# Fewer TensorE semaphore increments in the projection, expert and state-space phases of the fused SSM and MoE layer, with every wait rescaled

A Trainium2 kernel in raw Bass, reviewed for correctness before it was run.

## The reference

~~~python
import numpy as np
import jax
import jax.numpy as jnp
def _softmax(x, axis=-1):
    return jax.nn.softmax(x, axis=axis)
def _gelu(x):
    return jax.nn.gelu(x, approximate=True)
def _silu(x):
    return jax.nn.silu(x)
def _sigmoid(x):
    return jax.nn.sigmoid(x)
def _layernorm(x, axis=-1, eps=1e-05):
    m = jnp.mean(x, axis=axis, keepdims=True)
    v = jnp.var(x, axis=axis, keepdims=True)
    return (x - m) / jnp.sqrt(v + eps)
def _scatter_add(tgt, idx, src, axis=0):
    return tgt.at[idx].add(src)
def _segment_sum(src, seg, n):
    return jax.ops.segment_sum(src, seg, n)
kernel_name = 'mk_prb_d1_jaxref_r8_9cd6d6'
def setup_inputs(seed: int=0):
    np.random.seed(seed)
    _w = jnp.asarray
    def _L0_attn_setup():
        import jax, jax.numpy as jnp
        import numpy as np
        D_MODEL = 128
        HIDDEN = 256
        D_STATE = 16
        KERN = 3
        BATCH = 2
        SEQ = 256
        def _layernorm(x, g, b, eps=1e-05):
            m = jnp.mean(x, axis=-1, keepdims=True)
            v = jnp.var(x, axis=-1, keepdims=True)
            return (x - m) * jax.lax.rsqrt(v + eps) * g + b
        key = jax.random.key(seed)
        ks = jax.random.split(key, 10)
        w_scale = 0.02
        return {'x': jax.random.normal(ks[0], (BATCH, SEQ, D_MODEL), jnp.float32), 'W_x': jax.random.normal(ks[1], (HIDDEN, D_MODEL), jnp.float32) * w_scale, 'b_x': jnp.zeros((HIDDEN,), jnp.float32), 'W_g': jax.random.normal(ks[2], (HIDDEN, D_MODEL), jnp.float32) * w_scale, 'b_g': jnp.zeros((HIDDEN,), jnp.float32), 'conv_w': jax.random.normal(ks[3], (HIDDEN, 1, KERN), jnp.float32) * 0.3, 'conv_b': jnp.zeros((HIDDEN,), jnp.float32), 'A_raw': jax.random.normal(ks[4], (HIDDEN, D_STATE), jnp.float32), 'B_ssm': jax.random.normal(ks[5], (HIDDEN, D_STATE), jnp.float32), 'C_ssm': jax.random.normal(ks[6], (HIDDEN, D_STATE), jnp.float32), 'W_dt': jax.random.normal(ks[7], (HIDDEN, D_MODEL), jnp.float32) * w_scale, 'b_dt': jnp.zeros((HIDDEN,), jnp.float32), 'W_out': jax.random.normal(ks[8], (D_MODEL, HIDDEN), jnp.float32) * w_scale, 'b_out': jnp.zeros((D_MODEL,), jnp.float32), 'ln_g': jnp.ones((D_MODEL,), jnp.float32), 'ln_b': jnp.zeros((D_MODEL,), jnp.float32)}
    _L0_attn_in = _L0_attn_setup()
    def _L0_ffn_setup():
        import jax, jax.numpy as jnp
        import numpy as np
        HIDDEN = 128
        NUM_EXPERTS = 8
        TOP_K = 2
        B, S = (2, 256)
        key = jax.random.key(seed)
        k1, k2, k3, k4, k5 = jax.random.split(key, 5)
        d, dff, E = (HIDDEN, 4 * HIDDEN, NUM_EXPERTS)
        x = jax.random.normal(k1, (B, S, d), dtype=jnp.float32)
        W1 = jax.random.normal(k2, (E, d, dff), dtype=jnp.float32) * (1.0 / np.sqrt(d))
        b1 = jax.random.normal(k3, (E, dff), dtype=jnp.float32) * 0.01
        W2 = jax.random.normal(k4, (E, dff, d), dtype=jnp.float32) * (1.0 / np.sqrt(dff))
        b2 = jax.random.normal(k5, (E, d), dtype=jnp.float32) * 0.01
        return {'x': x, 'W1': W1, 'b1': b1, 'W2': W2, 'b2': b2}
    _L0_ffn_in = _L0_ffn_setup()
    _d = {'L0_attn_x': _L0_attn_in['x'], 'L0_attn_W_x': _L0_attn_in['W_x'], 'L0_attn_b_x': _L0_attn_in['b_x'], 'L0_attn_W_g': _L0_attn_in['W_g'], 'L0_attn_b_g': _L0_attn_in['b_g'], 'L0_attn_conv_w': _L0_attn_in['conv_w'], 'L0_attn_conv_b': _L0_attn_in['conv_b'], 'L0_attn_A_raw': _L0_attn_in['A_raw'], 'L0_attn_B_ssm': _L0_attn_in['B_ssm'], 'L0_attn_C_ssm': _L0_attn_in['C_ssm'], 'L0_attn_W_dt': _L0_attn_in['W_dt'], 'L0_attn_b_dt': _L0_attn_in['b_dt'], 'L0_attn_W_out': _L0_attn_in['W_out'], 'L0_attn_b_out': _L0_attn_in['b_out'], 'L0_attn_ln_g': _L0_attn_in['ln_g'], 'L0_attn_ln_b': _L0_attn_in['ln_b'], 'L0_ffn_W1': _L0_ffn_in['W1'], 'L0_ffn_b1': _L0_ffn_in['b1'], 'L0_ffn_W2': _L0_ffn_in['W2'], 'L0_ffn_b2': _L0_ffn_in['b2']}
    _x0 = _d['L0_attn_x']
    _d['L0_attn_x'] = jax.random.normal(jax.random.fold_in(jax.random.key(seed), 1), (32, 256, 128), dtype=_x0.dtype)
    del _x0
    return _d
def reference(L0_attn_x, L0_attn_W_x, L0_attn_b_x, L0_attn_W_g, L0_attn_b_g, L0_attn_conv_w, L0_attn_conv_b, L0_attn_A_raw, L0_attn_B_ssm, L0_attn_C_ssm, L0_attn_W_dt, L0_attn_b_dt, L0_attn_W_out, L0_attn_b_out, L0_attn_ln_g, L0_attn_ln_b, L0_ffn_W1, L0_ffn_b1, L0_ffn_W2, L0_ffn_b2):
    def _L0_attn_ref(x, W_x, b_x, W_g, b_g, conv_w, conv_b, A_raw, B_ssm, C_ssm, W_dt, b_dt, W_out, b_out, ln_g, ln_b):
        import jax, jax.numpy as jnp
        import numpy as np
        D_MODEL = 128
        HIDDEN = 256
        D_STATE = 16
        KERN = 3
        BATCH = 2
        SEQ = 256
        def _layernorm(x, g, b, eps=1e-05):
            m = jnp.mean(x, axis=-1, keepdims=True)
            v = jnp.var(x, axis=-1, keepdims=True)
            return (x - m) * jax.lax.rsqrt(v + eps) * g + b
        u = jnp.einsum('bld,hd->blh', x, W_x) + b_x
        g = jax.nn.sigmoid(jnp.einsum('bld,hd->blh', x, W_g) + b_g)
        pad = conv_w.shape[-1] // 2
        h = jax.lax.conv_general_dilated(jnp.transpose(u, (0, 2, 1)), conv_w, window_strides=(1,), padding=[(pad, pad)], feature_group_count=conv_w.shape[0], dimension_numbers=('NCH', 'OIH', 'NCH')) + conv_b[None, :, None]
        h = jnp.transpose(h, (0, 2, 1))
        u = u * g + h * (1.0 - g)
        dt = jax.nn.softplus(jnp.einsum('bld,hd->blh', x, W_dt) + b_dt).mean(axis=(0, 1))
        dt = jnp.clip(dt, 0.001, 2.0)
        A = -jax.nn.softplus(A_raw)
        A_d = jnp.exp(A * dt[:, None])
        B_d = (A_d - 1.0) / (A + 1e-06) * B_ssm
        Bsz, L, H = u.shape
        S = A_d.shape[1]
        def step(carry, u_t):
            new = A_d[None] * carry + B_d[None] * u_t[:, :, None]
            y_t = jnp.einsum('bhs,hs->bh', new, C_ssm)
            return (new, y_t)
        init = jnp.zeros((Bsz, H, S), dtype=u.dtype)
        _, ys = jax.lax.scan(step, init, jnp.transpose(u, (1, 0, 2)))
        y = jnp.transpose(ys, (1, 0, 2))
        out = jnp.einsum('blh,dh->bld', y, W_out) + b_out
        return _layernorm(x + out, ln_g, ln_b)
    def _L0_ffn_ref(x, W1, b1, W2, b2):
        import jax, jax.numpy as jnp
        import numpy as np
        HIDDEN = 128
        NUM_EXPERTS = 8
        TOP_K = 2
        B, S = (2, 256)
        Bm, Sm, d = x.shape
        E = W1.shape[0]
        x_flat = x.reshape(-1, d)
        h = jnp.mod(x_flat[:, :TOP_K].sum(axis=1).astype(jnp.int32), E)
        sel = jnp.stack([h, jnp.mod(h + 1, E)], axis=1)
        def step(acc, params):
            e, W1e, b1e, W2e, b2e = params
            w = jnp.any(sel == e, axis=1).astype(x.dtype) / TOP_K
            y = jnp.maximum(x_flat @ W1e + b1e, 0.0) @ W2e + b2e
            return (acc + w[:, None] * y, None)
        init = jnp.zeros_like(x_flat)
        out_flat, _ = jax.lax.scan(step, init, (jnp.arange(E), W1, b1, W2, b2))
        return out_flat.reshape(Bm, Sm, d)
    x = L0_attn_x
    xn = _layernorm(x, axis=-1)
    x = x + _L0_attn_ref(xn, L0_attn_W_x, L0_attn_b_x, L0_attn_W_g, L0_attn_b_g, L0_attn_conv_w, L0_attn_conv_b, L0_attn_A_raw, L0_attn_B_ssm, L0_attn_C_ssm, L0_attn_W_dt, L0_attn_b_dt, L0_attn_W_out, L0_attn_b_out, L0_attn_ln_g, L0_attn_ln_b) + _L0_ffn_ref(xn, L0_ffn_W1, L0_ffn_b1, L0_ffn_W2, L0_ffn_b2)
    return x
_drawn_inputs = setup_inputs
def setup_inputs(seed=0):
    import zlib
    import numpy as np
    out = dict(_drawn_inputs(seed))
    spreads = {'L0_attn_b_x': (0.0, 0.1),
     'L0_attn_b_g': (0.0, 0.8),
     'L0_attn_conv_b': (0.0, 0.1),
     'L0_attn_b_dt': (0.0, 2.0),
     'L0_attn_b_out': (0.0, 0.1),
     'L0_attn_ln_g': (1.0, 0.2),
     'L0_attn_ln_b': (0.0, 0.1)}
    factors = {'L0_attn_W_g': 5.976, 'L0_attn_W_dt': 64.0, 'L0_ffn_b1': 23.194, 'L0_ffn_b2': 8.0}
    for name, (base, spread) in spreads.items():
        noise = np.random.default_rng([zlib.crc32(name.encode()), seed]).standard_normal(out[name].shape)
        drawn = base * np.exp(spread * noise) if base else spread * noise
        out[name] = jnp.asarray(drawn.astype(out[name].dtype))
    for name, factor in factors.items():
        out[name] = (out[name] * factor).astype(out[name].dtype)
    return out
~~~

## The kernel before

This version passed the check below.

Parts that the change does not touch are left out, as marked.

~~~python
from contextlib import ExitStack
import concourse.bass as bass
from concourse import mybir
ALU = mybir.AluOpType
ACT = mybir.ActivationFunctionType
AX_X = mybir.AxisListType.X
F32 = mybir.dt.float32
F32R = mybir.dt.float32r
BF16 = mybir.dt.bfloat16
I32 = mybir.dt.int32
U32 = mybir.dt.uint32
P = 128
Q = 32
NQ = P // Q
FT = 256
EPS = 1e-5
SOFT = 20.0
DT_MIN, DT_MAX = 0.001, 2.0
ROUND = 12582912.0
def ssm_moe_layer(nc, x, W_x, b_x, W_g, b_g, conv_w, conv_b, A_raw, B_ssm, C_ssm, W_dt, b_dt,
                  W_out, b_out, ln_g, ln_b, W1, b1, W2, b2, out):
    B, L, D = x.shape
    H, S = A_raw.shape
    E, _, DFF = W1.shape
    assert D == P and H % P == 0 and DFF % P == 0 and L % P == 0
    NTOK = B * L
    NT = NTOK // P
    HB = H // P
    KB = DFF // P
    NC = L // Q
    BC = B * NC
    CH = 512
    NCH = NTOK // CH
    TPC = CH // P
    NG = P // NQ
    NPAIR = HB * NG // 2
    PPB = NG // 2
    MAXT = (NTOK + E * (FT - 1)) // FT
    ROWS = (MAXT + 3) * FT
    PIECES = [0, NT // 8, NT // 2, NT]
    QT = len(PIECES) - 1
    NACT = [6, 12, 23]
    XT8 = NT // 8
    GB = 4
    NGATE = B // GB
    FH = FT // P
    CUT = [0, 4, 6, 8, 10, 12, 14, 16]
    NF = len(CUT) - 1
    NYP = 8
    NLOW = 4
    with ExitStack() as ctx:
        def sb(name, shape, dt=F32):
            return ctx.enter_context(nc.sbuf_tensor(name, shape, dt))
        def sem(name):
            return ctx.enter_context(nc.semaphore(name))
        xs_dram = nc.dram_tensor("sorted_tokens", [ROWS, D], F32).ap()
        ys_dram = nc.dram_tensor("sorted_outputs", [ROWS, D], F32).ap()
        xn_dram = nc.dram_tensor("normalised_tokens", [NTOK, D], F32).ap()
        RA = sb("RA", [P, NTOK])
        RB = sb("RB", [P, HB, NTOK])
        RC = sb("RC", [P, HB, NTOK])
        XN = RA[:, :].rearrange("p (t d) -> p t d", d=D)
        UT = [RA[:, :].rearrange("p (g c) -> p g c", g=NG), RC[:, 0, :].rearrange("p (g c) -> p g c", g=NG)]
        YT = [RC[:, 1, :], RA[:, :]]
        INTRA = RB[:, 0, 0:NTOK // 2].rearrange("p (g m) -> p g m", m=2 * Q)
        NGRP = HB * NG
        INJ = RB[:, 1, 0:NGRP * NQ * S].rearrange("p (g m) -> p g m", m=NQ * S)
        READ = RB[:, 1, NGRP * NQ * S:NGRP * NQ * S + NPAIR * P].rearrange("p (r m) -> p r m", m=P)
        RR = sb("RR", [P, 7 * CH], F32R)
        NSLOT = 4
# ... lines 71 to 73 left out
        needr = sb("needr", [1, MAXT + 3], I32)
        xh = [RR[:, s * CH:(s + 1) * CH] for s in range(2)]
        xl = [RR[:, (2 + s) * CH:(3 + s) * CH] for s in range(2)]
        PW = RR[:, 4 * CH:4 * CH + 2 * 3 * HB * P].rearrange("p (v j m) -> p v j m", v=2, m=P)
        W1h = [RR[:, o * DFF:(o + 1) * DFF] for o in (0, 1, 4)]
        W1l = [RR[:, o * DFF:(o + 1) * DFF] for o in (2, 3, 5)]
        XT = sb("XT", [P, 2 * FT], F32R)
        XTX = sb("XTX", [P, 4 * FT])
        XTF, XSIN = XTX[:, 0:2 * FT], XTX[:, 2 * FT:4 * FT]
        NTT = MAXT + 3
        TEXP = 26
        assert TEXP < NTOK // FT
        AR = sb("AR", [P, 11 * CH])
        ZERO = AR[:, 0:2 * CH]
        mb = [AR[:, (2 + s) * CH:(3 + s) * CH] for s in range(2)]
        eb = [AR[:, (4 + s) * CH:(5 + s) * CH] for s in range(2)]
        junk = AR[:, 6 * CH:7 * CH]
        W2S = [AR[:, s * DFF:(s + 1) * DFF].rearrange("p (k d) -> p k d", k=KB) for s in range(3)]
        RAWX = sb("RAWX", [P, DFF])
        W1RAW = [AR[:, 3 * CH:4 * CH], AR[:, 9 * CH:10 * CH], AR[:, 10 * CH:11 * CH], RAWX[:, :]]
# ... lines 94 to 97 left out
        HID = [AR[:, (4 + 2 * n) * CH:(6 + 2 * n) * CH].rearrange("p (k t) -> p k t", k=KB) for n in range(2)]
        YSB = AR[:, 8 * CH:9 * CH]
        TG = AR[:, 9 * CH:11 * CH]
        identity = sb("identity", [P, P])
        vrows = sb("vrows", [8 + E * KB, P])
        VC = sb("VC", [P, 8 + E * KB])
        bx, bg, bdt, cb = (VC[:, 2 * n:2 * n + 2] for n in range(4))
        B1C = VC[:, 8:8 + E * KB].rearrange("p (e k) -> p e k", e=E)
        cw = sb("cw", [P, HB, 3])
        cwn = sb("cwn", [P, HB, 3])
# ... lines 108 to 137 left out
        cmask = sb("cmask", [P, B * NC], BF16)
        A32 = sb("A32", [P, NPAIR])
        AP2 = sb("AP2", [P, 2, NPAIR])
        half4 = sb("half4", [P, 2, NQ])
        half = sb("half", [P, 2])
# ... lines 143 to 146 left out
        VG = (1, 3, 11, 12, 13, 15)
# ... lines 148 to 152 left out
        o = [0]
        def carve(region, n, dt=F32):
            a = region[:, o[0]:o[0] + n]
            o[0] += n
            return a if dt == F32 else a.bitcast(dt)
        RC1 = RC[:, 1, :]
        WRAW = carve(RC1, (3 * HB + HB) * D).rearrange("p (j d) -> p j d", d=D)
        WT = carve(RC1, 3 * HB * P)
        WOP = carve(RC1, HB * P).rearrange("p (b h) -> p b h", b=HB)
        ST = carve(RC1, NT * 6).rearrange("p (t k) -> p t k", k=6)
# ... lines 163 to 165 left out
        OH = carve(RC1, E * NT // 2, BF16)
        PI = carve(RC1, E * NT)
        PA = carve(RC1, E * NT)
        ONE = carve(RC1, E * NT)
        NUL = carve(RC1, P // 2, BF16)
        ONEB = carve(RC1, P // 2, BF16)
# ... lines 172 to 177 left out
        EX = carve(RC1, NS2).rearrange("p (b s j) -> p b s j", b=HB, s=S)
        ER = carve(RC1, HB * S * Q).rearrange("p (b s j) -> p b s j", b=HB, s=S)
        KP = carve(RC1, HB * (2 * Q - 1)).rearrange("p (b j) -> p b j", b=HB)
        TA = carve(RC1, HB * (Q + 1) * Q)
        TB = carve(RC1, HB * (Q + 1) * Q)
        D0 = [AR[:, 0:2 * BC], RAWX[:, :]]
        SX = [AR[:, 2 * (n + 1) * BC:2 * (n + 2) * BC] for n in range(2)]
        NDUO = NPAIR // 2
        DPB = PPB // 2
        TB8 = 8
        NB8 = NT // TB8
        TC = TB8 * D
        def batch(region, k):
            return region[:, k * TC:(k + 1) * TC].rearrange("p (t d) -> p t d", d=D)
        NAR = NB8 // 2
        GA = [batch(AR[:, 3 * CH:], n) for n in range(NAR)] + [batch(RB[:, 0, NTOK // 2:], n) for n in range(NB8 - NAR)]
        TH = NTOK // 4
        VV = [batch(RB[:, 1, o4:], k) for o4 in (0, 2 * TH, TH, 3 * TH) for k in range(2)]
        assert NB8 == 8 and NG * P == NTOK // 2 and NG * NQ * S == NTOK // 4 and PPB * P == NTOK // 4
        PS = ctx.enter_context(nc.psum_tensor("PS", [P, 8, 512], F32))
        ps = [PS[:, n, :] for n in range(8)]
        XB = [batch(RC[:, 1, :], NB8 - NAR + n) for n in range(NAR - 1)] + [batch(XTX[:, :], 0)] + [batch(RB[:, 0, :], n) for n in range(NB8 - NAR)]
# ... lines 200 to 244 left out
        s_iot = sem("tile_numbers_ready")
        s_need = sem("blocks_needed_ready")
        s_needr = sem("blocks_needed_in_a_row")
        s_xt = [sem(f"chunk_transposed_{s}") for s in range(2)]
        s_hi = [sem(f"chunk_high_ready_{s}") for s in range(2)]
        s_lo = [sem(f"chunk_low_ready_{s}") for s in range(2)]
        s_pr = [[sem(f"projected_{n}_{hb}") for hb in range(HB)] for n in ("dt", "u", "g")]
        s_min = [sem(f"clamped_ready_{hb}") for hb in range(HB)]
        s_sumx = sem("x_summed")
        s_sumv = sem("dt_input_summed")
        s_sumr = sem("dt_input_sum_read")
        s_ue = [sem(f"u_stored_{hb}") for hb in range(HB)]
        s_ge = [sem(f"z_stored_{hb}") for hb in range(HB)]
# ... lines 258 to 273 left out
        s_xlo = sem("sorted_tile_low_ready")
        s_m1 = [sem(f"expert_{n}_hidden") for n in "ab"]
        s_re = [sem(f"expert_{n}_relu") for n in "ab"]
        s_m2 = sem("expert_output_summed")
        s_ysb = sem("expert_output_in_sbuf")
        s_yad = sem("expert_bias_added")
        s_yst = sem("expert_output_stored")
        s_inj = sem("injection_ready")
        s_d0 = sem("decay_row_ready")
        s_scan = sem("states_ready")
        s_yps = sem("pair_output_ready")
        s_yev = sem("pair_output_in_sbuf")
        s_ytr = sem("y_piece_transposed")
        s_gat = [sem(f"expert_outputs_gathered_{n}") for n in range(NB8)]
        s_xr = [sem(f"x_reloaded_{n}") for n in range(NB8)]
        s_po = sem("projection_out_ready")
        s_sq = sem("last_squares_summed_scalar")
# ... lines 291 to 297 left out
        xn_v = xn_dram.rearrange("(t p) d -> p t d", p=P)
        xs_v = xs_dram.rearrange("(t k b) (q a) -> q t b k a", k=FT // Q, b=Q, q=NQ)
        ys_v = ys_dram.rearrange("(t h p) d -> t p h d", h=FH, p=P)
        xs_z = xs_dram.rearrange("(p r) d -> p (r d)", p=P)
        ZR = 2 * CH // D
        XSR = ROWS // P
        NZ = -(-XSR // ZR)
        YR = (ROWS - NTOK) // P
        NY = -(-YR // ZR)
        small = [(vrows[0:2, :], b_x.rearrange("(b p) -> b p", p=P)), (vrows[2:4, :], b_g.rearrange("(b p) -> b p", p=P)),
                 (vrows[4:6, :], b_dt.rearrange("(b p) -> b p", p=P)), (vrows[6:8, :], conv_b.rearrange("(b p) -> b p", p=P)),
                 (vrows[8:8 + E * KB, :], b1.rearrange("e (k p) -> (e k) p", p=P)),
                 (cw[:, :, :], conv_w.rearrange("(b p) o k -> p b (o k)", p=P)),
                 (Araw[:, :, :], A_raw.rearrange("(b p) s -> p b s", p=P)),
# ... lines 312 to 317 left out
        NSMALL = len(small)
        def slot(i):
            return bass.ds((i & 1) * FT, FT)
        def tile_of(region, i):
            return region[:, slot(i)].rearrange("p (h d) -> p h d", h=FH)
        def gate_cols(n):
            return slice(n * GB * L, (n + 1) * GB * L)
# ... lines 325 to 330 left out
        def _(sp):
# ... lines 332 to 334 left out
            for dst, src in small:
                sp.dma_start(dst, src, allow_slow_non_contiguous=True).then_inc(s_small, 16)
            sp.wait_ge(s_zero, 1)
            for n in range(NZ):
# ... lines 339 to 361 left out
            sp.wait_ge(s_need, 1)
            sp.dma_start(needr[:, :], need[0:MAXT + 3, 0:1], allow_slow_non_contiguous=True).then_inc(s_needr, 16)
            for c in range(6, 12):
                store_xn(c)
# ... lines 366 to 368 left out
            def load_tile(t):
                for q in range(NQ):
                    part = xs_v[q][t] if isinstance(t, int) else xs_v[q][bass.ds(t, 1)].rearrange("o b k a -> b (o k) a")
                    sp.dma_start(XSIN[Q * q:Q * q + Q, slot(t)].rearrange("p (k a) -> p k a", a=Q), part).then_inc(s_xs, 16)
            wait_rows(slice(0, 1))
            load_tile(0)
# ... lines 375 to 445 left out
            sp.wait_ge(s_tt, bounds[E] + 3)
            sp.sem_inc(s_xs, 16 * NQ * (NTT - NTOK // FT - 3))
            sp.wait_ge(s_m2, bounds[E])
            sp.sem_inc(s_step2, 1)
            sp.wait_ge(s_yst, bounds[E] * 16 + 32)
            sp.sem_inc(s_step2, 1)
            sp.wait_ge(s_mat, 1)
            for n in range(NAR - 1):
                load_x(n)
            sp.wait_ge(s_tt, NTT)
            load_x(NAR - 1)
            sp.wait_ge(s_yps, PPB)
            sp.wait_ge(s_xnd, 16 * NCH)
            for n in range(NAR):
                load_xn(n)
            sp.wait_ge(s_yps, NPAIR)
            for n in range(NAR, NB8):
                load_xn(n)
            for n in range(NAR, NB8):
                load_x(n)
            for n in range(NB8 - 1):
                sp.wait_ge(s_fo, n + 1)
# ... lines 468 to 475 left out
        def _(pool):
            nc.gpsimd.memset(ZERO, 0.0).then_inc(s_zero, 1)
            nc.gpsimd.iota(jv[:, :], [[1, Q + 1]], base=0, channel_multiplier=0,
                           allow_small_or_imprecise_dtypes=True).then_inc(s_jv, 1)
            nc.gpsimd.iota(jr[:, :], [[-1, Q]], base=Q - 1, channel_multiplier=0,
                           allow_small_or_imprecise_dtypes=True).then_inc(s_jv, 1)
            nc.gpsimd.memset(identity[:, :], 0.0).then_inc(s_const, 1)
            nc.gpsimd.memset(NUL, 0.0).then_inc(s_const, 1)
# ... lines 484 to 489 left out
            nc.gpsimd.affine_select(out=cmask[:, :].rearrange("p (b c) -> p b c", c=NC),
                                    in_=cmask[:, :].rearrange("p (b c) -> p b c", c=NC), compare_op=ALU.is_gt,
                                    fill=0.0, base=0, pattern=[[0, B], [1, NC]], channel_multiplier=0).then_inc(s_const, 1)
            for dst, pattern, base, step in ((tile1, [[0, 1]], 1, 1), (tile256, [[0, 1]], FT, FT), (e64, [[NT, E]], 0, 0)):
                nc.gpsimd.iota(dst, pattern, base=base, channel_multiplier=step, allow_small_or_imprecise_dtypes=True
                               ).then_inc(s_iot, 1)
            pool.wait_ge(s_wraw, 64)
# ... lines 497 to 499 left out
            for q in range(QT):
                pool.wait_ge(s_nmr, q + 1)
                for t in range(PIECES[q], PIECES[q + 1] - NACT[q]):
                    if q == QT - 2 and t == PIECES[q] + 8:
                        pool.wait_ge(s_wr, 2)
                        pool.wait_ge(s_wh, 2)
                        nc.gpsimd.tensor_tensor(PW[:, 1, :, :].rearrange("p j m -> p (j m)"), WT,
                                                PW[:, 0, :, :].rearrange("p j m -> p (j m)").bitcast(F32), ALU.subtract).then_inc(s_wl, 1)
                    ins = nc.gpsimd.tensor_scalar(XN[:, t, :], XN[:, t, :], mean[:, t:t + 1], rstd[:, t:t + 1],
                                                  ALU.subtract, ALU.mult)
# ... lines 510 to 541 left out
            def low_part(i):
                pool.wait_ge(s_xtr, i + 1)
                nc.gpsimd.tensor_tensor(XT[:, FT:2 * FT], XTF[:, slot(i)], XT[:, 0:FT].bitcast(F32), ALU.subtract
                                        ).then_inc(s_xlo, 1)
            for g in range(E):
                if 1 <= g < E - 1:
                    k = g + 2
                    pool.wait_ge(s_wph, k - 2)
                    nc.gpsimd.tensor_tensor(W1l[k % 3], W1RAW[raw_slot(k)], W1h[k % 3].bitcast(F32), ALU.subtract
                                            ).then_inc(s_wps, 1)
                if g >= 1:
# ... lines 553 to 566 left out
            pool.wait_ge(s_tt, total + 3)
            pool.sem_inc(s_xlo, NTT - NTOK // FT)
            pool.wait_ge(s_yst, total * 16 + 32)
            pool.sem_inc(s_step, 1)
            pool.wait_ge(s_mat, 1)
            early = 6 * NPAIR // 5
            for n in range(NB8):
                for t in range(TB8):
                    k = n * TB8 + t
                    if 3 <= k < early:
                        pool.wait_ge(s_yps, 5 * k // 6 - 1)
                    elif k >= early + 4:
                        pool.wait_ge(s_po, (k - early) // 2 - 1)
                    nc.gpsimd.indirect_dma_start(out=GA[n][:, t, :], out_offset=None, in_=ys_dram,
                                                 in_offset=bass.IndirectOffsetOnAxis(
                                                     ap=posi[:, n * TB8 + t:n * TB8 + t + 1], axis=0),
                                                 compute_op=ALU.bypass).then_inc(s_gat[n], 16)
        @block.scalar
        def _(act):
# ... lines 586 to 594 left out
                nc.scalar.activation(lt[5][:, c], lt[1][:, c], ACT.Ln, bias=epst).then_inc(s_act, 1)
                act.wait_ge(s_act, q + 1)
                nc.scalar.activation(rstd[:, c], lt[5][:, c], ACT.Exp, scale=-0.5).then_inc(s_lny, 1)
            def high(s, i):
                act.wait_ge(s_xt[s], i + 1)
                if not isinstance(i, int) or i:
                    act.wait_ge(s_pr[2][HB - 1], i * 2 + (s - 1))
                nc.scalar.activation(xh[s], ps[s], ACT.Copy, accum_out=sumx[:, bass.ds(i * 2 + s, 1)]).then_inc(s_hi[s], 1)
            def normalise(q):
                act.wait_ge(s_nmr, q + 1)
                for t in range(PIECES[q + 1] - NACT[q], PIECES[q + 1]):
                    if t == NT - NACT[QT - 1]:
                        high(0, 0)
# ... lines 608 to 611 left out
            def weights():
                act.wait_ge(s_wt, 4 * HB)
                PWH = PW[:, 0, :, :].rearrange("p j m -> p (j m)")
# ... lines 615 to 619 left out
            for q in range(QT):
                quarter(q)
                if q == QT - 1:
                    act.wait_ge(s_vt, 1)
                    nc.scalar.activation(VC[:, :], ps[2][:, 0:8 + E * KB], ACT.Copy).then_inc(s_vc, 1)
                normalise(q)
                if q == QT - 2:
                    weights()
            def gate_input(c):
                for hb in range(HB):
                    act.wait_ge(s_pr[2][hb], c + 1)
                    nc.scalar.activation(RC[:, hb, bass.ds(c * CH, CH)], ps[6 + hb], ACT.Identity,
                                         bias=bg[:, hb:hb + 1]).then_inc(s_ge[hb], 1)
            def softplus(c, blocks=range(HB)):
                for hb in blocks:
                    act.wait_ge(s_min[hb], c + 1)
                    nc.scalar.activation(eb[hb], mb[hb], ACT.Exp).then_inc(s_exp[hb], 1)
# ... lines 637 to 662 left out
                act.wait_ge(s_w1[raw_slot(k)], 16)
                nc.scalar.activation(W1h[k], W1RAW[raw_slot(k)], ACT.Copy).then_inc(s_wsh, 1)
            high_weights(0)
            act.wait_ge(s_tt, 1)
            nc.scalar.activation(XT[:, 0:FT], XTF[:, 0:FT], ACT.Copy).then_inc(s_xtr, 1)
            softplus(NCH - 1)
            act.wait_ge(s_pr[2][HB - 1], NCH)
            high_weights(1)
            gate_input(NCH - 1)
            NPIECE = HB * NGATE
            RCF = RC[:, :, :].rearrange("p b t -> p (b t)")
            def gate_piece(n):
                z = RCF[:, bass.ds(n * (GB * L), GB * L)]
                nc.scalar.activation(z, z, ACT.Tanh, scale=0.5).then_inc(s_sig, 1)
            def place_tile(i):
                act.wait_ge(s_tt, i + 1)
                act.wait_ge(s_xlo, i)
                nc.scalar.activation(XT[:, 0:FT], XTF[:, slot(i)], ACT.Copy).then_inc(s_xtr, 1)
            def hidden(g, i):
                for n in range(2):
                    e = (g + n) % E
                    for k in range(KB):
                        if k % 2 == 0:
                            act.wait_ge(s_m1[n], i * KB + (k + 2))
                        nc.scalar.activation(HID[n][:, k, :], ps[2 * n + k // 2][:, (k % 2) * FT:(k % 2 + 1) * FT],
                                             ACT.Relu, bias=B1C[:, e, k:k + 1]).then_inc(s_re[n], 1)
            def output(i):
                act.wait_ge(s_m2, i + 1)
                act.wait_ge(s_yst, i * 16 + 16)
                for h in range(FH):
                    ins = nc.scalar.activation(YSB[:, bass.ds((i & 1) * FT + h * D, D)], ps[5 + h][:, 0:D], ACT.Copy, scale=0.5)
                ins.then_inc(s_ysb, 1)
            for hb in range(HB):
# ... lines 696 to 739 left out
            decay(0)
            decay(1)
            for r in range(NPAIR):
                hb, rp = divmod(r, PPB)
                if r % 2 == 0 and 1 <= r // 2 < NDUO - 1:
                    decay(r // 2 + 1)
                act.wait_ge(s_yps, r + 1)
                nc.scalar.activation(UT[hb][:, 2 * rp:2 * rp + 2, :],
                                     PS[:, 2 + 2 * (r % 3):4 + 2 * (r % 3), 0:BC], ACT.Copy).then_inc(s_yev, 1)
            nc.scalar.preload_act_table_set("natural_log_exp_and_others")
            def scale_groups(k):
                act.wait_ge(s_fr, k + 1)
                for g in range(CUT[k], CUT[k + 1]):
# ... lines 753 to 776 left out
        def _(dve):
# ... lines 778 to 782 left out
            V = nc.vector
# ... lines 784 to 832 left out
                link(V.tensor_tensor(y, y, a, ALU.mult))
                V.scalar_tensor_tensor(nmr[:, c], mean[:, c], -1.0, rstd[:, c], ALU.mult, ALU.mult).then_inc(s_nmr, 1)
            def low(s, i):
                dve.wait_ge(s_hi[s], i + 1)
                V.tensor_tensor(xl[s], ps[s], xh[s].bitcast(F32), ALU.subtract).then_inc(s_lo[s], 1)
            def clamp(c, hb):
                dve.wait_ge(s_pr[0][hb], c + 1)
                if not isinstance(c, int) or c:
                    dve.wait_ge(s_exp[hb], c)
                V.scalar_tensor_tensor(mb[hb], ps[2 + hb], bdt[:, hb:hb + 1], softc.broadcast_to([P, CH]), ALU.add, ALU.min,
                                       accum_out=acc2[:, hb, bass.ds(c, 1)]).then_inc(s_min[hb], 1)
            def store_u(c, hb):
                dve.wait_ge(s_pr[1][hb], c + 1)
                V.tensor_tensor(RB[:, hb, bass.ds(c * CH, CH)], ps[4 + hb], bx[:, hb:hb + 1].broadcast_to([P, CH]),
                                ALU.add).then_inc(s_ue[hb], 1)
            for q in range(QT):
                statistics(q)
            scales(QT - 1)
            link(V.tensor_tensor(xd, xd, rstd[:, :].rearrange("p (t o) -> p t o", o=1).broadcast_to([P, NT, 2]), ALU.mult))
# ... lines 852 to 877 left out
            V.tensor_tensor(PA, ps[6], PI, ALU.add).then_inc(s_rkd, 1)
            link(V.tensor_scalar(qf, cnt, 1.0, 1.0 / FT, ALU.max, ALU.mult))
            link(V.tensor_scalar(qf, qf, 0.5 - 0.5 / FT, ROUND, ALU.add, ALU.add))
            link(V.tensor_scalar(nt, qf, ROUND, None, ALU.subtract))
            link(V.tensor_tensor_scan(ts9[:, 1:E + 1], ONE[:, 0:E], nt, 0.0, ALU.mult, ALU.add))
            V.tensor_copy(tsi[:, :], ts9[:, 1:E + 1]).then_inc(s_bnd, 1)
            link(V.scalar_tensor_tensor(pad, ts9[:, 0:E], float(FT), e9[:, 0:E], ALU.mult, ALU.subtract))
            clamp(0, 1)
            for hb in range(HB):
# ... lines 887 to 892 left out
            def split_low(k):
                dve.wait_ge(s_wsh, k + 1)
                V.tensor_tensor(W1l[k % 3], W1RAW[raw_slot(k)], W1h[k % 3].bitcast(F32), ALU.subtract).then_inc(s_ws, 1)
            def low_tile(i):
                dve.wait_ge(s_xtr, i + 1)
                V.tensor_tensor(XT[:, FT:2 * FT], XTF[:, slot(i)], XT[:, 0:FT].bitcast(F32), ALU.subtract
                                ).then_inc(s_xlo, 1)
            done = [0]
            def tiles_to(n):
                for i in range(done[0], min(n, NTT)):
                    dve.wait_ge(s_xs, 16 * NQ * (i + 1))
                    if i >= 2:
                        dve.wait_ge(s_xlo, i - 1)
                        dve.wait_ge(s_tt, i - 1)
                    V.transpose(XTF[:, slot(i)].rearrange("p (k b) -> p k b", b=Q),
                                XSIN[:, slot(i)].rearrange("p (k a) -> p k a", a=Q)).then_inc(s_tt, 1)
                    done[0] = i + 1
            def step(s, i, last=False):
                c = i * 2 + s
                clamp(c, 0)
# ... lines 913 to 953 left out
            step(0, NCH // 2 - 1)
            step(1, NCH // 2 - 1, last=True)
            split_low(1)
            tiles_to(3)
# ... lines 958 to 966 left out
            for hb in range(HB):
                for n in range(NGATE):
# ... lines 969 to 988 left out
                    if hb == 0 and n == 0:
                        low_tile(2)
                        dve.wait_ge(s_ysb, 2)
                        dve.wait_ge(s_b2, 3)
                        V.tensor_tensor(YSB[:, 0:FT].rearrange("p (h d) -> p h d", h=FH), YSB[:, 0:FT].rearrange("p (h d) -> p h d", h=FH),
                                        b2p[:, :].rearrange("p (o d) -> p o d", o=1).broadcast_to([P, FH, D]), ALU.add).then_inc(s_yad, 1)
                    link(V.tensor_tensor(z, u, TG, ALU.add))
# ... lines 996 to 1059 left out
            KT = TA[:, 0:HB * Q * S].rearrange("p (b j s) -> p b j s", b=HB, s=S)
# ... lines 1061 to 1067 left out
            TO = TA[:, 0:HB * Q * Q].rearrange("p (b i j) -> p b i j", b=HB, j=Q)
            TT = TB[:, 0:HB * Q * Q].rearrange("p (b g i) -> p b g i", b=HB, i=Q)
# ... lines 1070 to 1078 left out
            IE = TA[:, 0:HB * S * Q].rearrange("p (b s j) -> p b s j", b=HB, s=S)
            IT = TB[:, 0:HB * S * Q].rearrange("p (b g s) -> p b g s", b=HB, s=S)
# ... lines 1081 to 1094 left out
            RD = TA.rearrange("p (b i x) -> p b i x", b=HB, x=Q)
# ... lines 1096 to 1108 left out
            RT = TB.rearrange("p (r a i) -> p a r i", a=2, i=Q + 1)
# ... lines 1110 to 1121 left out
            tiles_to(MAXT)
            dve.wait_ge(s_re[0], total * KB)
            for n in range(2):
                ins = V.memset(ps[n][:, :].rearrange("p (b c) -> p b c", c=NC)[:, :, 0], 0.0)
            ins.then_inc(s_mat, 1)
            tiles_to(MAXT + 1)
            def y_piece(hb, n):
                if n == 0:
                    dve.wait_ge(s_yev, (hb + 1) * PPB)
                if hb == 0 and NB8 - NAR <= n < NB8 - 1:
                    dve.wait_ge(s_xb, n - (NB8 - NAR) + 1)
# ... lines 1133 to 1137 left out
                dve.wait_ge(s_xg[n], 16)
                V.tensor_tensor(GA[n], GA[n], XB[n], ALU.add).then_inc(s_xb, 1)
            XQ = (DPB - 3, DPB + 1, DPB + 4)
            dve.wait_ge(s_m2, total)
            for q in range(NDUO):
                if q >= 2:
                    dve.wait_ge(s_yps, 2 * q - 2)
                dve.wait_ge(s_d0, 2 * q + 2)
                dve.wait_ge(s_inj, q + 1)
                V.tensor_tensor_scan(SX[q % 2], D0[q % 2], ps[q % 2], 0.0, ALU.mult, ALU.add).then_inc(s_scan, 1)
                if q >= DPB:
                    y_piece(0, q - DPB)
                if q == 2:
                    tiles_to(NTT)
# ... lines 1152 to 1232 left out
        def _(pe):
            T = nc.tensor
            pe.wait_ge(s_const, 6)
            pe.wait_ge(s_wraw, 64)
            for n in range(4 * HB):
                bank = n // 4 if n < 3 * HB else 3
                if n == 3 * HB:
                    pe.wait_ge(s_wpm, HB)
                src = WRAW[:, n, :] if n < 3 * HB else WOP[:, n - 3 * HB, :]
                T.transpose(ps[bank][:, (n % 4) * P:(n % 4 + 1) * P], src, identity[:, :]).then_inc(s_wt, 1)
            pe.wait_ge(s_small, 16 * NSMALL)
            R = 8 + E * KB
# ... lines 1245 to 1258 left out
            def project(s, i, parts=range(3), with_bounds=range(0)):
                c = i * 2 + s
                pe.wait_ge(s_lo[s], i + 1)
                for j in parts:
                    free = (s_min, s_ue, s_ge)[j]
                    for hb in range(HB):
                        if not isinstance(c, int) or c:
                            pe.wait_ge(free[hb], c)
                        n, bank = j * HB + hb, ps[2 + 2 * j + hb]
                        T.matmul(bank, PW[:, 0, n, :], xh[s], start=True, stop=False)
                        T.matmul(bank, PW[:, 0, n, :], xl[s], start=False, stop=False)
                        T.matmul(bank, PW[:, 1, n, :], xh[s], start=False, stop=True).then_inc(s_pr[j][hb], 1)
                        if n < len(with_bounds):
                            bounds.extend(expert_bounds(pe, [with_bounds[n]]))
            pe.wait_ge(s_wl, 1)
            pe.wait_ge(s_wo, 1)
            pe.wait_ge(s_vc, 1)
            project(0, 0, [0])
            pe.wait_ge(s_oh, 1)
            T.matmul(ps[6], NUL, OH, start=True, stop=True).then_inc(s_rank, 1)
            T.matmul(ps[7], ONEB, OH, start=True, stop=True).then_inc(s_rank, 1)
            project(0, 0, [1])
            pe.wait_ge(s_rkd, 1)
# ... lines 1282 to 1295 left out
            for hb in range(HB):
                for v in range(2):
                    ins = T.matmul(ps[1][:, hb:hb + 1], PW[:, v, hb, :].bitcast(F32), sumt[:, :], start=(v == 0), stop=(v == 1))
            ins.then_inc(s_sumv, 1)
            project(1, i, [1, 2])
            for hb in range(HB):
                pe.wait_ge(s_min[hb], NCH)
            for g in range(E):
# ... lines 1304 to 1307 left out
                with pe.Fori(bounds[g], bounds[g + 1]) as i:
                    pe.wait_ge(s_xlo, i + 1)
                    for n in range(2):
                        slot = (g + n) % 3
                        if n == 1 and g < 2:
                            pe.wait_ge(s_ws, g + 2)
                        elif n == 1:
                            pe.wait_ge(s_wps, g - 1)
                        for k in range(KB):
                            bank = ps[2 * n + k // 2][:, (k % 2) * FT:(k % 2 + 1) * FT]
                            w = slice(k * P, (k + 1) * P)
                            T.matmul(bank, W1h[slot][:, w], XT[:, 0:FT], start=True, stop=False)
                            T.matmul(bank, W1h[slot][:, w], XT[:, FT:2 * FT], start=False, stop=False)
                            T.matmul(bank, W1l[slot][:, w], XT[:, 0:FT], start=False, stop=True).then_inc(s_m1[n], 1)
                    if g == 0:
                        pe.wait_ge(s_ue[1], NCH)
                        pe.wait_ge(s_ge[0], NCH)
                    pe.wait_ge(s_ysb, i + 1)
                    for n in range(2):
                        slot = (g + n) % 3
                        if n == 1:
                            pe.wait_ge(s_w2[slot], 32 * ((g + 1) // 3 + 1))
                        for k in range(KB):
                            pe.wait_ge(s_re[n], i * KB + (k + 1))
                            for h in range(FH):
                                ins = T.matmul(ps[5 + h][:, 0:D], HID[n][:, k, h * P:(h + 1) * P], W2S[slot][:, k, :],
                                               start=(n == 0 and k == 0), stop=(n == 1 and k == KB - 1))
                    ins.then_inc(s_m2, 1)
            pe.wait_ge(s_mat, 1)
            def inject(q):
                hb, dp = divmod(q, DPB)
                if q >= 2:
                    pe.wait_ge(s_scan, q - 1)
                for k in range(2):
                    for ab in range(2):
                        g = 4 * dp + 2 * k + ab
                        u = UT[hb][:, g, :].rearrange("p (b c) -> p b c", c=NC)[:, :, 0:NC - 1]
                        for w in range(2):
                            r0 = 64 * w + 32 * ab
                            dst = ps[q % 2][r0:r0 + 32, k * BC:(k + 1) * BC].rearrange(
                                "p (b c) -> p b c", c=NC)[:, :, 1:NC]
                            ins = T.matmul(dst, INJ[:, hb * NG + g, 32 * w:32 * w + 32], u, start=True, stop=True)
                ins.then_inc(s_inj, 1)
            def out_bank(r, w):
                return ps[2 + 2 * (r % 3) + w][:, 0:BC]
            inject(0)
            for q in range(NDUO):
                hb, dp = divmod(q, DPB)
                if q + 1 < NDUO:
                    inject(q + 1)
                for k in range(2):
# ... lines 1359 to 1364 left out
                    for ab in range(2):
                        g = 4 * dp + 2 * k + ab
                        for w in range(2):
                            h = slice(64 * w, 64 * w + 64)
                            T.matmul(out_bank(r, w)[64 * ab:64 * ab + 64, :], INTRA[h, hb * NG + g, :], UT[hb][h, g, :],
                                     start=True, stop=False)
                pe.wait_ge(s_scan, q + 1)
                for k in range(2):
                    r = 2 * q + k
                    for w in range(2):
                        rows = slice(64 * w, 64 * w + 64)
                        ins = T.matmul(out_bank(r, w), READ[rows, r, :], SX[q % 2][rows, k * BC:(k + 1) * BC],
                                       start=False, stop=True)
                    ins.then_inc(s_yps, 1)
            def first_half(n):
                pe.wait_ge(s_ytr, n * NYP // (NT // 4) + 1)
                pe.wait_ge(s_xr[n // 2], 16)
                if n >= 8:
                    pe.wait_ge(s_fn, scaled(n - 8)[0])
                    pe.wait_ge(s_fp, scaled(n - 8)[1])
                T.matmul(ps[n % 8].rearrange("p (t d) -> p t d", d=D), first[:, :],
                         bop[:, :].rearrange("p (o d) -> p o d", o=1).broadcast_to([P, 4, D]), start=True, stop=False)
                T.matmul(ps[n % 8], identity[:, :], VV[n // 2][:, 4 * (n % 2):4 * (n % 2) + 4, :].rearrange("p t d -> p (t d)"),
                         start=False, stop=False)
                for t in range(4 * n, 4 * n + 4):
                    T.matmul(vpsum(t), YT[0][:, t * P:(t + 1) * P], WoT[:, 0, :], start=False, stop=False)
            def second_half(n):
                pe.wait_ge(s_ytr, NYP + n * NYP // (NT // 4) + 1)
                for t in range(4 * n, 4 * n + 4):
                    ins = T.matmul(vpsum(t), YT[1][:, t * P:(t + 1) * P], WoT[:, 1, :], start=False, stop=(t % 4 == 3))
                ins.then_inc(s_po, 1)
            first_half(0)
            first_half(1)
            pe.wait_ge(s_yev, NPAIR)
            for n in range(NT // 4):
                second_half(n)
                if n + 2 < NT // 4:
                    first_half(n + 2)
_INS = ['x', 'W_x', 'b_x', 'W_g', 'b_g', 'conv_w', 'conv_b', 'A_raw', 'B_ssm', 'C_ssm', 'W_dt', 'b_dt', 'W_out', 'b_out',
        'ln_g', 'ln_b']
_INS = ['L0_attn_' + n for n in _INS] + ['L0_ffn_' + n for n in ('W1', 'b1', 'W2', 'b2')]
_OUTS = [((32, 256, 128), 'float32')]
def kernel(**inputs):
# ... lines 1408 to 1410 left out
    from concourse.bass_utils import run_bass_kernel_spmd as _run
    nc = _bacc.Bacc("TRN2", target_bir_lowering=False, num_devices=1, dynamic_dma_scratch_size=8192)
    arrays, args = {}, []
    for name in _INS:
        a = _np.ascontiguousarray(inputs[name])
        arrays[f"in_{name}_dram"] = a
        args.append(nc.dram_tensor(f"in_{name}_dram", a.shape, _mybir.dt.from_np(a.dtype), kind="ExternalInput").ap())
    for i, (shape, dtype) in enumerate(_OUTS):
        dt = _mybir.dt.from_np(_np.dtype(dtype))
        args.append(nc.dram_tensor(f"out_{i}_dram", shape, dt, kind="ExternalOutput").ap())
    ssm_moe_layer(nc, *args)
# ... lines 1422 to 1425 left out
~~~

## The change

TensorE signals less often. The projections signal once per weight matrix and chunk instead of once per 128-row half, the expert hidden layer once per PSUM bank instead of once per 256-column half, and the state-space output once per two pairs. Each increment rides on the last matmul of its group, and TensorE finishes matmuls in order, so one increment stands for the whole group. The waits on ScalarE, VectorE, GpSimd and SP are recounted in the new units. The aim is to shorten the tail that serialised semaphore updates add to TensorE.

~~~diff
--- before.py
+++ after.py
@@ -247,9 +247,9 @@
         s_needr = sem("blocks_needed_in_a_row")
         s_xt = [sem(f"chunk_transposed_{s}") for s in range(2)]
         s_hi = [sem(f"chunk_high_ready_{s}") for s in range(2)]
         s_lo = [sem(f"chunk_low_ready_{s}") for s in range(2)]
-        s_pr = [[sem(f"projected_{n}_{hb}") for hb in range(HB)] for n in ("dt", "u", "g")]
+        s_pr = [sem(f"projected_{n}") for n in ("dt", "u", "g")]
         s_min = [sem(f"clamped_ready_{hb}") for hb in range(HB)]
         s_sumx = sem("x_summed")
         s_sumv = sem("dt_input_summed")
         s_sumr = sem("dt_input_sum_read")
@@ -280,9 +280,9 @@
         s_yst = sem("expert_output_stored")
         s_inj = sem("injection_ready")
         s_d0 = sem("decay_row_ready")
         s_scan = sem("states_ready")
-        s_yps = sem("pair_output_ready")
+        s_yps = sem("two_pairs_output_ready")
         s_yev = sem("pair_output_in_sbuf")
         s_ytr = sem("y_piece_transposed")
         s_gat = [sem(f"expert_outputs_gathered_{n}") for n in range(NB8)]
         s_xr = [sem(f"x_reloaded_{n}") for n in range(NB8)]
@@ -453,13 +453,13 @@
             for n in range(NAR - 1):
                 load_x(n)
             sp.wait_ge(s_tt, NTT)
             load_x(NAR - 1)
-            sp.wait_ge(s_yps, PPB)
+            sp.wait_ge(s_yps, DPB)
             sp.wait_ge(s_xnd, 16 * NCH)
             for n in range(NAR):
                 load_xn(n)
-            sp.wait_ge(s_yps, NPAIR)
+            sp.wait_ge(s_yps, NDUO)
             for n in range(NAR, NB8):
                 load_xn(n)
             for n in range(NAR, NB8):
                 load_x(n)
@@ -573,9 +573,9 @@
             for n in range(NB8):
                 for t in range(TB8):
                     k = n * TB8 + t
                     if 3 <= k < early:
-                        pool.wait_ge(s_yps, 5 * k // 6 - 1)
+                        pool.wait_ge(s_yps, (5 * k // 6) // 2)
                     elif k >= early + 4:
                         pool.wait_ge(s_po, (k - early) // 2 - 1)
                     nc.gpsimd.indirect_dma_start(out=GA[n][:, t, :], out_offset=None, in_=ys_dram,
                                                  in_offset=bass.IndirectOffsetOnAxis(
@@ -597,9 +597,9 @@
                 nc.scalar.activation(rstd[:, c], lt[5][:, c], ACT.Exp, scale=-0.5).then_inc(s_lny, 1)
             def high(s, i):
                 act.wait_ge(s_xt[s], i + 1)
                 if not isinstance(i, int) or i:
-                    act.wait_ge(s_pr[2][HB - 1], i * 2 + (s - 1))
+                    act.wait_ge(s_pr[2], i * 2 + (s - 1))
                 nc.scalar.activation(xh[s], ps[s], ACT.Copy, accum_out=sumx[:, bass.ds(i * 2 + s, 1)]).then_inc(s_hi[s], 1)
             def normalise(q):
                 act.wait_ge(s_nmr, q + 1)
                 for t in range(PIECES[q + 1] - NACT[q], PIECES[q + 1]):
@@ -625,10 +625,10 @@
                 normalise(q)
                 if q == QT - 2:
                     weights()
             def gate_input(c):
+                act.wait_ge(s_pr[2], c + 1)
                 for hb in range(HB):
-                    act.wait_ge(s_pr[2][hb], c + 1)
                     nc.scalar.activation(RC[:, hb, bass.ds(c * CH, CH)], ps[6 + hb], ACT.Identity,
                                          bias=bg[:, hb:hb + 1]).then_inc(s_ge[hb], 1)
             def softplus(c, blocks=range(HB)):
                 for hb in blocks:
@@ -665,9 +665,9 @@
             high_weights(0)
             act.wait_ge(s_tt, 1)
             nc.scalar.activation(XT[:, 0:FT], XTF[:, 0:FT], ACT.Copy).then_inc(s_xtr, 1)
             softplus(NCH - 1)
-            act.wait_ge(s_pr[2][HB - 1], NCH)
+            act.wait_ge(s_pr[2], NCH)
             high_weights(1)
             gate_input(NCH - 1)
             NPIECE = HB * NGATE
             RCF = RC[:, :, :].rearrange("p b t -> p (b t)")
@@ -682,9 +682,9 @@
                 for n in range(2):
                     e = (g + n) % E
                     for k in range(KB):
                         if k % 2 == 0:
-                            act.wait_ge(s_m1[n], i * KB + (k + 2))
+                            act.wait_ge(s_m1[n], i * (KB // 2) + (k // 2 + 1))
                         nc.scalar.activation(HID[n][:, k, :], ps[2 * n + k // 2][:, (k % 2) * FT:(k % 2 + 1) * FT],
                                              ACT.Relu, bias=B1C[:, e, k:k + 1]).then_inc(s_re[n], 1)
             def output(i):
                 act.wait_ge(s_m2, i + 1)
@@ -742,9 +742,9 @@
             for r in range(NPAIR):
                 hb, rp = divmod(r, PPB)
                 if r % 2 == 0 and 1 <= r // 2 < NDUO - 1:
                     decay(r // 2 + 1)
-                act.wait_ge(s_yps, r + 1)
+                act.wait_ge(s_yps, r // 2 + 1)
                 nc.scalar.activation(UT[hb][:, 2 * rp:2 * rp + 2, :],
                                      PS[:, 2 + 2 * (r % 3):4 + 2 * (r % 3), 0:BC], ACT.Copy).then_inc(s_yev, 1)
             nc.scalar.preload_act_table_set("natural_log_exp_and_others")
             def scale_groups(k):
@@ -835,15 +835,15 @@
             def low(s, i):
                 dve.wait_ge(s_hi[s], i + 1)
                 V.tensor_tensor(xl[s], ps[s], xh[s].bitcast(F32), ALU.subtract).then_inc(s_lo[s], 1)
             def clamp(c, hb):
-                dve.wait_ge(s_pr[0][hb], c + 1)
+                dve.wait_ge(s_pr[0], c + 1)
                 if not isinstance(c, int) or c:
                     dve.wait_ge(s_exp[hb], c)
                 V.scalar_tensor_tensor(mb[hb], ps[2 + hb], bdt[:, hb:hb + 1], softc.broadcast_to([P, CH]), ALU.add, ALU.min,
                                        accum_out=acc2[:, hb, bass.ds(c, 1)]).then_inc(s_min[hb], 1)
             def store_u(c, hb):
-                dve.wait_ge(s_pr[1][hb], c + 1)
+                dve.wait_ge(s_pr[1], c + 1)
                 V.tensor_tensor(RB[:, hb, bass.ds(c * CH, CH)], ps[4 + hb], bx[:, hb:hb + 1].broadcast_to([P, CH]),
                                 ALU.add).then_inc(s_ue[hb], 1)
             for q in range(QT):
                 statistics(q)
@@ -1140,9 +1140,9 @@
             XQ = (DPB - 3, DPB + 1, DPB + 4)
             dve.wait_ge(s_m2, total)
             for q in range(NDUO):
                 if q >= 2:
-                    dve.wait_ge(s_yps, 2 * q - 2)
+                    dve.wait_ge(s_yps, q - 1)
                 dve.wait_ge(s_d0, 2 * q + 2)
                 dve.wait_ge(s_inj, q + 1)
                 V.tensor_tensor_scan(SX[q % 2], D0[q % 2], ps[q % 2], 0.0, ALU.mult, ALU.add).then_inc(s_scan, 1)
                 if q >= DPB:
@@ -1266,9 +1266,11 @@
                             pe.wait_ge(free[hb], c)
                         n, bank = j * HB + hb, ps[2 + 2 * j + hb]
                         T.matmul(bank, PW[:, 0, n, :], xh[s], start=True, stop=False)
                         T.matmul(bank, PW[:, 0, n, :], xl[s], start=False, stop=False)
-                        T.matmul(bank, PW[:, 1, n, :], xh[s], start=False, stop=True).then_inc(s_pr[j][hb], 1)
+                        ins = T.matmul(bank, PW[:, 1, n, :], xh[s], start=False, stop=True)
+                        if hb == HB - 1:
+                            ins.then_inc(s_pr[j], 1)
                         if n < len(with_bounds):
                             bounds.extend(expert_bounds(pe, [with_bounds[n]]))
             pe.wait_ge(s_wl, 1)
             pe.wait_ge(s_wo, 1)
@@ -1317,9 +1319,11 @@
                             bank = ps[2 * n + k // 2][:, (k % 2) * FT:(k % 2 + 1) * FT]
                             w = slice(k * P, (k + 1) * P)
                             T.matmul(bank, W1h[slot][:, w], XT[:, 0:FT], start=True, stop=False)
                             T.matmul(bank, W1h[slot][:, w], XT[:, FT:2 * FT], start=False, stop=False)
-                            T.matmul(bank, W1l[slot][:, w], XT[:, 0:FT], start=False, stop=True).then_inc(s_m1[n], 1)
+                            ins = T.matmul(bank, W1l[slot][:, w], XT[:, 0:FT], start=False, stop=True)
+                            if k % 2 == 1:
+                                ins.then_inc(s_m1[n], 1)
                     if g == 0:
                         pe.wait_ge(s_ue[1], NCH)
                         pe.wait_ge(s_ge[0], NCH)
                     pe.wait_ge(s_ysb, i + 1)
@@ -1374,9 +1378,9 @@
                     for w in range(2):
                         rows = slice(64 * w, 64 * w + 64)
                         ins = T.matmul(out_bank(r, w), READ[rows, r, :], SX[q % 2][rows, k * BC:(k + 1) * BC],
                                        start=False, stop=True)
-                    ins.then_inc(s_yps, 1)
+                ins.then_inc(s_yps, 1)
             def first_half(n):
                 pe.wait_ge(s_ytr, n * NYP // (NT // 4) + 1)
                 pe.wait_ge(s_xr[n // 2], 16)
                 if n >= 8:
~~~

## The check

The check is the build for the chip, then a run in the instruction-level simulator with its race detector on. The run must end, and the outputs must be finite and agree with the reference within bounds. The ways it can end:

A. it passes
B. a data race: two accesses to the same memory (SBUF, PSUM or DRAM) that nothing orders, a PSUM bank conflict among them
C. a semaphore race: a wait that different increments can meet, or an increment or clear that is not ordered with a wait and can change what the wait sees
D. deadlock or hang: instructions wait on each other for ever, whether the build finds the cycle, the simulator stops, or the run times out
E. NaN or inf turns up in an output or on the way
F. wrong values: finite, but they differ from the reference by more than the check allows
G. a read of memory that was never written or still holds another tile's data, or an access out of bounds
H. the build refuses the kernel: no space, an operand or instruction that the hardware rules do not allow, or a check of the builder such as low-precision accumulation
I. the chip stops the program with an error

## The review, before the run

Sizes: NCH=16, HB=2, KB=4, NPAIR=32, PPB=16, NDUO=16, DPB=8. Each coarser wait must cover the old event, and no producer may need something that comes only after that wait.

**One increment for several matmuls.** TensorE completes matmuls in program order (the Trainium skill, "TensorE: Matmul & The Clock Gate"). The old kernel already relied on this: `s_m2` covers ps[5] and ps[6], and `s_inj` covers eight matmuls. Each `ins` is the group's last matmul. `ins.then_inc(s_yps, 1)` now follows the `k` loop, so it sits on k=1, w=1.

**`s_pr`, coverage.** The increment sits on hb=1, so `s_pr[j] >= c + 1` is the same event as the old `s_pr[j][1] >= c + 1`, which implies the old hb=0 event. The wait in `high` on `i * 2 + (s - 1)` already used hb=1, so reuse of `xh` is unchanged. `gate_input`, `clamp` and `store_u` only wait longer for hb=0. Every visible `project` call covers both halves, so the count per j is 16.

**`s_pr`, liveness.**
- `clamp(c, 0)` now also needs the hb=1 dt matmul of chunk c. That matmul waits for `s_min[1] >= c`, meaning `clamp(c-1, 1)`.
- VectorE must therefore issue `clamp(c-1, 1)` before `clamp(c, 0)`. `clamp(0, 1)` stands before the loop and `step` opens with `clamp(c, 0)`, which fits. The rest of `step` is not shown.
- `store_u(c, 0)` similarly needs `store_u(c-1, 1)` first.
- `gate_input` handles both halves together, so `s_ge[1] >= c` comes from the previous call.
- For c=0, `project(0, 0, [0])` has no `free` wait and runs both halves before the wait on `s_oh`.
- With `with_bounds`, the increment comes before the register reads of its own half.

**`s_m1`.** There are two increments per tile and per n, after k=1 and k=3. ScalarE waits for `i * 2 + 1` at k=0 and `i * 2 + 2` at k=2. The old waits, `i*4 + 2` and `i*4 + 4`, named the same matmuls. The last wait still proves that TensorE has read all of `XT`, so the next `place_tile` is safe. An expert group with no tokens still gets one tile (`max(cnt, 1)`), counted the same on both sides.

**`s_yps`, coverage.**
- VectorE: scan q reuses `SX[q % 2]`, read by duo q-2. `q - 1` means duos 0 to q-2 are done, the old `2q - 2` pairs.
- SP: 16 pairs become 8 duos and 32 become 16, the same events.
- ScalarE: `r // 2 + 1` is the same event for odd r and a later one for even r.
- GpSimd: with x = 5k//6, the old wait was x-1 pairs and the new one is 2·(x//2) pairs, never fewer. At k=3 it is 1 duo. At k=37, the last below `early`=38, it is 15 of 16.

**`s_yps`, liveness.**
- ScalarE at r=2q waits for all of duo q. Banks rotate by `r % 3`, so pair 2q+1 reuses the banks of pair 2q-2, which belongs to duo q-1 and was evacuated two steps earlier. Pair 2q reuses those of 2q-3.
- Scan q needs `s_d0 >= 2 * q + 2`. `decay(q)` was issued at r=2q-2, and decay 0 and 1 before the loop. `inject(q + 1)` needs `s_scan >= q`. No cycle closes.
- Gathers: if VectorE consumes batches 0, 1, 2 at q=5, 9, 12, as `XQ` suggests, their last gathers need `s_yps` of 2, 6 and 9. The scans already issued allow 6, 10 and 13.
- `y_piece(0, 0)` at q=8 needs `s_yev >= 16`, so `s_yps >= 8`, which scan 7 allows.

**Other checks.** No address, shape, dtype, start/stop flag or arithmetic changes, so numerics, PSUM accumulation groups and uninitialised reads stay as in the passing version. `DPB` and `NDUO` are defined before the engine blocks. Each of the three semaphores is incremented only by TensorE in the code shown.

**Least trust.** The unseen body of `step`, where half-by-half order now matters, and the chance that an omitted line waits on one of these semaphores in old units. Either would hang. The visible order and the complete set of rescaled waits argue against both.

A 92%, B 1.5%, C 1%, D 3.5%, E 0.3%, F 0.6%, G 0.3%, H 0.6%, I 0.2%.
Forecast: A

## The result

The version passed the check. It also gave the right result on a Trainium2 chip.

## Which parts matter

Each of these was run through the same check:

- the change without its part at lines 457 to 577 (from `sp.wait_ge(s_yps, PPB)`) of the kernel before: deadlocked ("DeadlockException: Deadlock detected! / simulate(): machine quiescent with 52 timeline(s) still parked — deadlock: /   core 0 I-1268: parked on SemWait { wait: SyncWait { sync_type: semaphore, id: 214, ant_name: Some("two_pairs_output_ready"), wait_mode: sem_ge_imm, wait_value: Some(16), wait_reg: None }, receive_overhead_ns: 0 }")

## Why

**One signal for a group.** The change rests on TensorE finishing matmuls in program order. The Trainium skill's page "TensorE: Matmul & The Clock Gate" reports this as measured, and says a single increment on the last matmul is sound. Each increment sits on the last matmul of its group: `if hb == HB - 1` for `s_pr`, `if k % 2 == 1` for `s_m1`, and after the `k` loop for `s_yps`. An increment on the first half instead would let VectorE or ScalarE read a result still being written. That slip was not run.

**The counts.** NPAIR is 32 and NDUO is 16, so `s_yps` now ends at 16 instead of 32. Every wait on it had to be recounted.
- The run without the part at lines 457 to 577 shows this for SP and GpSimd. SP kept PPB = 16 and NPAIR = 32, and GpSimd kept `5 * k // 6 - 1`.
- That GpSimd wait reaches 17 at k = 22 and 29 at k = 37. These values and SP's 32 are above 16, so they can never be met.
- The tool reported a wait for 16 still parked on `two_pairs_output_ready`, so the count had stopped short of 16.
- SP's first wait asks for 16, and so do GpSimd's at k = 21 and ScalarE's at r = 30 and 31. The message does not name the engine.
- One account of the early stop is as follows. GpSimd's old wait at k = 15, the last gather of batch 1, asks for 11. If VectorE consumes batch 1 at q = 9, its scan 10 comes later in code order. Only ten scans have then been issued, so the count stays at 10. The call is in omitted lines, so this is not settled.

**SX reuse.** `dve.wait_ge(s_yps, q - 1)` comes before scan q. It proves that duos 0 to q-2 are done, and duo q-2 is the last reader of `SX[q % 2]`. With q-2 this wait alone would not prove it; the order would then rest on `dve.wait_ge(s_inj, q + 1)`, since TensorE issues `inject(q)` after the last matmul of duo q-2. With the old `2 * q - 2`, scan 3 would wait for four duos. The fourth duo needs scan 3 itself, which comes after that wait on VectorE. Neither was run.

**Output banks.** TensorE has three bank sets, chosen by `r % 3`, and ScalarE now waits for both pairs of a duo. Pair 2q+1 reuses the set of pair 2q-2, which belongs to duo q-1 and has already been signalled. No pair needs a set that is held by a pair of its own duo. A signal per four pairs would break this: the fourth pair needs the first pair's set, whose evacuation would wait for the signal (not run).

**Reuse of INTRA.** For n ≥ NAR, `XB` overlays `INTRA` in the lower half of `RB[:, 0, :]`. SP issues its last loads only after `sp.wait_ge(s_yps, NDUO)`, the same event as 32 pairs before.

**Gather pacing.** The new GpSimd wait `(5 * k // 6) // 2` asks for 2, 6 and 9 at the last gathers of batches 0, 1 and 2. If VectorE consumes them at q = 5, 9 and 12, the issued scans allow 6, 10 and 13.

**Hidden layer.** The old ScalarE waits `i*4 + 2` and `i*4 + 4` and the new `i*2 + 1` and `i*2 + 2` name the same matmuls. Both halves of the PSUM bank are finished before either is read, as before.

**Projections.** `s_pr` now fires on the second half only, so the first half's readers start later. This stays live only if VectorE clamps half 1 of chunk c-1 before half 0 of chunk c. `clamp(0, 1)` before the loop and `clamp(c, 0)` at the top of `step` agree with that. The rest of `step` is left out, and the passing run is what closes the point.

No run isolates the `s_pr` or `s_m1` parts, and no timing is shown.

## On a chip

A simulator pass leaves open whether matmuls on silicon complete in issue order, so that one increment may stand for several, and whether PSUM bank collisions appear under real timing. The order rests on the skill's TensorE page and the collision risk on its PSUM page. The version also gave the right result on a Trainium2 chip, which covers the runs made there and not every timing.

## The review in hindsight

The forecast was right. The deciding step was to test each rescaled wait twice: "Each coarser wait must cover the old event, and no producer may need something that comes only after that wait." The `s_yps` numbers carried it: 16 pairs to 8 duos and 32 to 16 for SP, and 2, 6 and 9 against 6, 10 and 13 for the gathers. The run with the SP and GpSimd waits left in pair units deadlocked on that semaphore, which agrees with the review's remark that a wait in old units is dangerous.

One sentence is too broad: "Either would hang." A small old-unit value on `s_yps` could still be met, only later than meant, as VectorE's old wait of 2 at q = 2 would be. A remaining `s_pr[j][hb]` would index a single semaphore rather than wait in wrong units. This did not affect the forecast.

## What to carry to other kernels

When one increment comes to stand for several events, list every waiter on every engine and compare its largest value with the new total; the run with two engines' waits left in old units deadlocked. Then check both directions: the coarser wait must cover the old event, and the group's producer must not need a buffer that is freed only after its own signal. Put the increment on the last matmul of the group, since the skill reports that matmuls complete in program order.
